# A change to a kernel

A Trainium2 kernel in raw Bass. Each change is traced through the code before it is run; then its result is given, and at the end why.

## The inputs

From the reference program:

~~~python
kernel_name = 'mk_xattn_ffn_d4_seqx_r8_e4fb69'
~~~

The reference program's inputs, by name, type and shape:

~~~text
x: float32 [64, 64, 128]
ctx_768: float32 [64, 64, 96]
L0_xattn_Wq: float32 [128, 1024]
L0_xattn_Wk: float32 [96, 1024]
L0_xattn_Wv: float32 [96, 1024]
L0_xattn_Wo: float32 [1024, 128]
L0_xattn_bo: float32 [128]
L0_ffn_w1: float32 [8, 128, 352]
L0_ffn_w3: float32 [8, 128, 352]
L0_ffn_w2: float32 [8, 352, 128]
L1_xattn_W_d2v: float32 [128, 96]
L1_xattn_b_d2v: float32 [128]
L1_xattn_W_img: float32 [128, 128]
L1_xattn_b_img: float32 [128]
L1_xattn_W_txt: float32 [128, 128]
L1_xattn_b_txt: float32 [128]
L1_xattn_W_att0: float32 [64, 128]
L1_xattn_b_att0: float32 [64]
L1_xattn_W_att1: float32 [64, 128]
L1_xattn_b_att1: float32 [64]
L1_xattn_W_f1: float32 [512, 256]
L1_xattn_b_f1: float32 [512]
L1_xattn_W_f2: float32 [128, 512]
L1_xattn_b_f2: float32 [128]
L1_ffn_W1: float32 [512, 128]
L1_ffn_b1: float32 [512]
L1_ffn_W2: float32 [128, 512]
L1_ffn_b2: float32 [128]
L2_xattn_wq: float32 [128, 128]
L2_xattn_bq: float32 [128]
L2_xattn_wk: float32 [96, 128]
L2_xattn_bk: float32 [128]
L2_xattn_wv: float32 [96, 128]
L2_xattn_bv: float32 [128]
L2_xattn_wo: float32 [128, 128]
L2_xattn_bo: float32 [128]
L2_ffn_w_ln1: float32 [128]
L2_ffn_w_ln2: float32 [128]
L2_ffn_W_kvd: float32 [128, 32]
L2_ffn_W_qd: float32 [128, 32]
L2_ffn_W_ku: float32 [32, 64]
L2_ffn_W_qu: float32 [32, 64]
L2_ffn_W_vu: float32 [32, 128]
L2_ffn_W_ropeq: float32 [32, 64]
L2_ffn_W_ropek: float32 [128, 64]
L2_ffn_W_o: float32 [128, 128]
L2_ffn_Wg_s: float32 [128, 128]
L2_ffn_Wu_s: float32 [128, 128]
L2_ffn_Wd_s: float32 [128, 128]
L2_ffn_Wg_r: float32 [7, 128, 128]
L2_ffn_Wu_r: float32 [7, 128, 128]
L2_ffn_Wd_r: float32 [7, 128, 128]
L2_ffn_W_router: float32 [128, 7]
L2_ffn_routing_bias: float32 [7]
L3_xattn_Wq: float32 [128, 1024]
L3_xattn_Wk: float32 [96, 1024]
L3_xattn_Wv: float32 [96, 1024]
L3_xattn_Wo: float32 [1024, 128]
L3_xattn_bo: float32 [128]
L3_ffn_W1: float32 [8, 128, 512]
L3_ffn_b1: float32 [8, 512]
L3_ffn_W2: float32 [8, 512, 128]
L3_ffn_b2: float32 [8, 128]
L3_ffn_Wr: float32 [128, 8]
L3_ffn_br: float32 [8]
~~~

## The kernel

This version passes the check below. Parts that the changes do not touch are left out, as marked.

~~~python
from contextlib import ExitStack
import concourse.bass as bass
from concourse import mybir
F32 = mybir.dt.float32
BF16 = mybir.dt.bfloat16
ALU = mybir.AluOpType
ACT = mybir.ActivationFunctionType
AX = mybir.AxisListType
RMAX = bass.bass_isa.ReduceOp.max
RADD = bass.bass_isa.ReduceOp.add
P = 128
D = 128
C = 96
BATCH, SEQ = 64, 64
# ... lines 15 to 25 left out
    def new(cls, nc, name):
        sem = nc.alloc_semaphore(name)
        cls.live.append(sem)
        return sem
# ... lines 30 to 35 left out
def after(eng, sem, count):
    if not isinstance(count, int) or count > 0:
        eng.wait_ge(sem, count)
# ... lines 39 to 51 left out
        def sb(name, shape, dt=F32):
            return ctx.enter_context(nc.sbuf_tensor(name, shape, dt))
        self.x = sb("x", [P, TILES, D])
        self.ctxT = sb("ctxT", [C + 1, TOK])
# ... lines 56 to 60 left out
        self.tmp = sb("tmp", [P, TILES])
# ... lines 62 to 65 left out
        self.ones = sb("ones", [P, P])
# ... lines 67 to 69 left out
        self.ps = [ctx.enter_context(nc.psum_tensor(f"bank{2 * i}_{2 * i + 1}", [P, 2, 512], F32))
                   for i in range(3)]
        self.r6 = ctx.enter_context(nc.psum_tensor("bank6", [P, 512], F32))
# ... lines 73 to 77 left out
        sem = self.load_even if side == "even" else self.load_odd
# ... lines 79 to 83 left out
    def __init__(self, nc, ctx, tag):
        self.chain = Signals.new(nc, f"{tag}_stat_step")
        self.root = Signals.new(nc, f"{tag}_root_ready")
        self.ready = Signals.new(nc, f"{tag}_rstd_ready")
def norm_stats_vector(dve, k, n, rms=False):
    me, mo = k.stats[:, :, 1], k.stats[:, :, 4]
    step = 0
    def link(ins):
        nonlocal step
        step += 1
        ins.then_inc(n.chain, 1)
        dve.wait_ge(n.chain, step)
# ... lines 96 to 117 left out
def norm_root_scalar(act, k, n, rms=False):
    act.wait_ge(n.chain, RMS_STEPS if rms else NORM_STEPS)
    act.activation(k.tmp2[:, :], k.var[:, :], ACT.Sqrt,
                   bias=0.0 if rms else k.eps[:, 0:1]).then_inc(n.root, 1)
# ... lines 122 to 127 left out
        self.k, self.kc, self.vc, self.scale = k, kc, vc, scale
        def sb(name, shape, dt=F32):
            return ctx.enter_context(nc.sbuf_tensor(f"{tag}_{name}", shape, dt))
        def sem(name):
            return Signals.new(nc, f"{tag}_{name}")
# ... lines 133 to 145 left out
        self.norm = NormSems(nc, ctx, tag)
# ... lines 147 to 153 left out
        self.shifted = sem("shifted")
# ... lines 155 to 158 left out
        self.turned = sem("turned")
# ... lines 160 to 164 left out
        self.updated = sem("updated")
        self.stats_done = sem("stats_done")
# ... lines 167 to 184 left out
        last = pe.transpose(a.T[:, p // 4, (p % 4) * P:(p % 4 + 1) * P],
                            a.prob[s % 2][:, 2 * p:2 * p + 2, :].rearrange("p h k -> p (h k)"),
                            a.k.ident[:, :])
# ... lines 188 to 203 left out
        last = pe.matmul(a.k.r6[:, 0:D], a.oT[:, h, :], a.wo[:, h, :], start=h == 0,
                         stop=h == H - 1 and bias is None)
    if bias is not None:
        last = pe.matmul(a.k.r6[:, 0:D], a.k.ones[0:1, :], bias, start=False, stop=True)
# ... lines 208 to 211 left out
        last = pe.transpose(a.k.r7[:, j * P:(j + 1) * P], a.xn[par][:, j, :], a.k.ident[:, :])
# ... lines 213 to 266 left out
        last = normalise(dve, a.k, a.xn[par][:, j:j + 1, :], m * 2 + j)
    last.then_inc(a.xn_ready, 1)
def copy_xnT_scalar(act, a, m, par, before=None):
# ... lines 270 to 275 left out
    def sb(name, shape):
        return ctx.enter_context(k.nc.sbuf_tensor(f"{tag}_{name}", shape, F32))
    class Fold:
        m = sb("m", [D, H, C])
        turned = [sb(f"turned{i}", [P, D + 2 * C]) for i in range(2)]
# ... lines 281 to 284 left out
        w_ready = Signals.new(k.nc, f"{tag}_w_ready")
# ... lines 286 to 299 left out
    wq, wk, wv, wo, _ = wide_weights(k)
# ... lines 301 to 369 left out
        bias = wide_weights(k)[4]
# ... lines 371 to 487 left out
QUAD = 4 * P
QUADS = TOK // QUAD
def linked(eng, sem):
    count = [0]
    def link(ins):
        count[0] += 1
        ins.then_inc(sem, 1)
        eng.wait_ge(sem, count[0])
    return link
# ... lines 497 to 499 left out
    def __init__(self, k, ctx, tag, rms=False, weight=None, xnT=None, xn_all=None):
        def sb(name, shape):
            return ctx.enter_context(k.nc.sbuf_tensor(f"{tag}_{name}", shape, F32))
        def sem(name):
            return Signals.new(k.nc, f"{tag}_{name}")
        self.k, self.rms, self.weight = k, rms, weight
        self.xnT = sb("xnT", [D, TOK]) if xnT is None else xnT
        self.groups = 2 if xn_all is None else QUADS
        self.xn = [sb(f"xn{i}", [P, 4, D]) for i in range(2)] if xn_all is None else [
            xn_all[:, 4 * n:4 * n + 4, :] for n in range(QUADS)]
        self.norm = NormSems(k.nc, ctx, tag)
        self.xn_ready = sem("xn_ready")
        self.turned = sem("turned")
        self.ready = sem("xnT_ready")
    def vector(self, dve):
        k = self.k
        norm_stats_vector(dve, k, self.norm, self.rms)
        for n in range(QUADS):
            if self.groups == 2:
                after(dve, self.turned, n - 1)
            for j in range(4):
                if self.rms:
                    last = dve.tensor_scalar(self.xn[n % self.groups][:, j, :], k.x[:, 4 * n + j, :],
                                             k.rstd[:, 4 * n + j:4 * n + j + 1], None, ALU.mult)
                else:
                    last = normalise(dve, k, self.xn[n % self.groups][:, j:j + 1, :], 4 * n + j)
            last.then_inc(self.xn_ready, 1)
    def tensor(self, pe, n):
        pe.wait_ge(self.xn_ready, n + 1)
        after(pe, self.ready, n - 1)
        bank = (self.k.r6, self.k.r7)[n % 2]
        for j in range(4):
            last = pe.transpose(bank[:, j * P:(j + 1) * P], self.xn[n % self.groups][:, j, :],
                                self.k.ident[:, :])
        last.then_inc(self.turned, 1)
# ... lines 535 to 551 left out
    w1, w3, w2 = ffn0_weights(k)
# ... lines 553 to 557 left out
def ffn0(k, load_next):
    nc = k.nc
    with ExitStack() as ctx:
        def sb(name, shape):
            return ctx.enter_context(nc.sbuf_tensor(f"l0f_{name}", shape, F32))
        def sem(name):
            return Signals.new(nc, f"l0f_{name}")
        tr = Turned(k, ctx, "l0f")
        w1, w3, w2 = ffn0_weights(k)
        gated = [sb(f"gated{i}", [P, QUAD]) for i in range(2)]
        hidden = [sb(f"hidden{i}", [P, QUAD]) for i in range(2)]
        gate_done, up_done = sem("gate_done"), sem("up_done")
        gated_ready, hidden_ready = sem("gated_ready"), sem("hidden_ready")
        down_done, down_ready = sem("down_done"), sem("down_ready")
        back_done, updated, stats_done = sem("back_done"), sem("updated"), sem("stats_done")
# ... lines 573 to 632 left out
        def _(dve):
# ... lines 634 to 640 left out
            for n in range(QUADS):
                dve.wait_ge(back_done, n + 1)
                xq = k.x[:, 4 * n:4 * n + 4, :].rearrange("p a d -> p (a d)")
# ... lines 644 to 648 left out
class Experts:
    def __init__(self, k, ctx, tag, xnT, experts, up, down, gated, bias1=None, bias2=None, weight=None):
        def sb(name, shape):
            return ctx.enter_context(k.nc.sbuf_tensor(f"{tag}_{name}", shape, F32))
        def sem(name):
            return Signals.new(k.nc, f"{tag}_{name}")
        self.k, self.xnT, self.experts, self.up, self.down = k, xnT, experts, up, down
        self.gated, self.bias1, self.bias2, self.weight = gated, bias1, bias2, weight
        self.chunks = 1 if gated else 4
        self.hidden = [sb(f"hidden{i}", [P, self.chunks, GT]) for i in range(2)]
        if gated:
            self.silu = [sb(f"silu{i}", [P, GT]) for i in range(2)]
            self.silu_ready = sem("silu_ready")
        self.up_done = sem("up_done")
        self.hidden_ready = sem("hidden_ready")
        self.down_done = sem("down_done")
        self.added = sem("added")
        self.stats_done = sem("stats_done")
    def loop(self, eng, unit):
        E = self.experts
        def pair(g0, static):
# ... lines 670 to 685 left out
    def tensor(self, pe):
        E = self.experts
        self.up_tensor(pe, 0, 0, 0, 0)
        def unit(v, g, e, par):
# ... lines 690 to 700 left out
            last.then_inc(self.down_done, 1)
        self.loop(pe, unit)
    def scalar(self, act):
        def unit(v, g, e, par):
# ... lines 705 to 712 left out
            for c in range(4):
                last = act.activation(self.hidden[par][:, c, :],
                                      banks[:, c // 2, (c % 2) * GT:(c % 2 + 1) * GT], ACT.Gelu,
                                      bias=self.bias1[:, 4 * e + c:4 * e + c + 1])
            last.then_inc(self.hidden_ready, 1)
        self.loop(act, unit)
    def vector(self, dve):
        k, E = self.k, self.experts
        def multiply(v, par):
# ... lines 722 to 724 left out
            dve.tensor_tensor(self.hidden[par][:, 0, :], self.silu[par][:, :], k.ps[par][:, 1, 0:GT],
                              ALU.mult).then_inc(self.hidden_ready, 1)
        if self.gated:
            multiply(0, 0)
        def unit(v, g, e, par):
            if self.gated and not (isinstance(v, int) and v == GROUPS * E - 1):
                multiply(v + 1, 1 - par)
            dve.wait_ge(self.down_done, v + 1)
# ... lines 733 to 737 left out
            else:
                for j in range(2):
                    xt = k.x[:, bass.ds(g * 2 + j, 1), :].rearrange("p a d -> p (a d)")
                    w = self.weight[:, bass.ds((g * 2 + j) * 8 + e, 1)]
                    last = dve.scalar_tensor_tensor(xt, k.ps[2][:, par, j * D:(j + 1) * D], w, xt,
                                                    ALU.mult, ALU.add)
                last.then_inc(self.added, 1)
            if e == E - 1:
# ... lines 746 to 748 left out
                        k.stats[:, bass.ds(g * 2 + j, 1), :].rearrange("p a d -> p (a d)"),
                        k.x[:, bass.ds(g * 2 + j, 1), :].rearrange("p a d -> p (a d)"))
# ... lines 751 to 784 stand in the diff
    return (w[:, 0:512].rearrange("p (c n) -> p c n", n=D), w[:, 512:1024],
            w[:, 1024:1028], w[0:1, 1028:1028 + D])
def load_ffn1(sp, k):
    w1, w2, b1, b2 = ffn1_weights(k)
    d = k.dram
    k.load(sp, "odd", w1, d["L1_ffn_W1"].rearrange("(c p) n -> p c n", p=P))
    k.load(sp, "odd", w2, d["L1_ffn_W2"])
# ... lines 792 to 794 left out
def ffn1(k, load_next):
    nc = k.nc
    with ExitStack() as ctx:
        def sb(name, shape):
            return ctx.enter_context(nc.sbuf_tensor(f"l1f_{name}", shape, F32))
        def sem(name):
            return Signals.new(nc, f"l1f_{name}")
        tr = Turned(k, ctx, "l1f")
        w1, w2, b1, b2 = ffn1_weights(k)
# ... lines 804 to 811 stand in the diff
        block = ctx.enter_context(nc.Block())
        @block.sync
        def _(sp):
# ... lines 815 to 824 stand in the diff
                last.then_inc(turned, 1)
# ... lines 826 to 828 left out
            pe.wait_ge(copied, 2)
            ex.tensor(pe)
        @block.scalar
        def _(act):
            norm_root_scalar(act, k, tr.norm)
            act.wait_ge(turned, 2)
            act.copy(up[:, 0, :], k.ps[0][:, 0, :]).then_inc(copied, 1)
            act.copy(down[:, 0, :, :].rearrange("p c n -> p (c n)"), k.ps[0][:, 1, :]).then_inc(copied, 1)
            for n in range(QUADS):
                tr.scalar(act, n)
# ... lines 839 to 849 stand in the diff
    def __init__(self, k, ctx, tag, experts):
        def sb(name, shape):
            return ctx.enter_context(k.nc.sbuf_tensor(f"{tag}_{name}", shape, F32))
        def sem(name):
            return Signals.new(k.nc, f"{tag}_{name}")
        self.k, self.E = k, experts
        self.index = sb("index", [P, TILES, experts])
        self.score = sb("score", [P, TILES, experts])
        self.soft = sb("soft", [P, TILES, experts])
        self.cand = sb("cand", [P, TILES, experts])
        self.hot = [sb(f"hot{i}", [P, TILES, experts]) for i in range(2)]
        self.top = [sb(f"top{i}", [P, TILES]) for i in range(2)]
        self.first = sb("first", [P, TILES])
        self.weight = sb("weight", [P, TILES * 8])
        self.index_ready = sem("index_ready")
        self.scored = sem("scored")
        self.ready = sem("score_ready")
        self.soft_ready = sem("soft_ready")
        self.step = sem("route_step")
        self.done = sem("routed")
    def tensor(self, pe, xnT, w, bias):
        for t in range(TILES):
            out = self.k.ps[2][:, 0, t * self.E:(t + 1) * self.E]
            pe.matmul(out, xnT[:, t * P:(t + 1) * P], w, start=True, stop=False)
            last = pe.matmul(out, self.k.ones[0:1, :], bias, start=False, stop=True)
        last.then_inc(self.scored, 1)
# ... lines 876 to 897 left out
def load_ffn3(sp, k):
    w1, w2, wr, br = ffn3_weights(k)
# ... lines 900 to 913 left out
class Places:
    def __init__(self, k, ctx, ro):
        def sb(name, shape, dt=F32):
            return ctx.enter_context(k.nc.sbuf_tensor(f"place_{name}", shape, dt))
        def sem(name):
            return Signals.new(k.nc, f"place_{name}")
        self.k, self.ro = k, ro
        self.before = sb("before", [P, P])
        self.not_first = sb("not_first", [P, E3, TILES])
        self.slot_index = sb("slot_index", [1, SLOTS, E3 - 1])
        self.count = sb("count", [P, E3, TILES])
# ... lines 925 to 949 left out
    def tensor(self, pe):
        pe.wait_ge(self.consts, 3)
        pe.wait_ge(self.chosen, 1)
        hot = self.ro.hot[0][:, :, :].rearrange("p t e -> p (t e)")
        n = TILES * E3
        pe.matmul(self.k.ps[2][:, 0, 0:n], self.before[:, :], hot, start=True, stop=True)
        pe.matmul(self.k.ps[2][:, 1, 0:n], self.k.ones[:, :], hot, start=True, stop=True).then_inc(
            self.counted, 1)
# ... lines 958 to 987 left out
def ffn3(k, out):
    nc = k.nc
    with ExitStack() as ctx:
        def sb(name, shape):
            return ctx.enter_context(nc.sbuf_tensor(f"l3f_{name}", shape, F32))
        def sem(name):
            return Signals.new(nc, f"l3f_{name}")
        w1, w2, wr, br = ffn3_weights(k)
# ... lines 996 to 999 left out
        rows = [sb(f"rows{i}", [P, D]) for i in range(4)]
        results = sb("results", [P, SLOTS, D])
        xsT = [sb(f"xsT{i}", [D, P]) for i in range(2)]
        hidden = [sb(f"hidden{i}", [P, F3]) for i in range(4)]
# ... lines 1004 to 1006 left out
        tr = Turned(k, ctx, "l3f", xn_all=xn)
# ... lines 1008 to 1013 left out
        up_done, biased, hidden_ready = sem("up_done"), sem("biased"), sem("hidden_ready")
        hidden_turned, hiddenT_ready = sem("hidden_turned"), sem("hiddenT_ready")
        down_done, result_ready, results_out = sem("down_done"), sem("result_ready"), sem("results_out")
        gathered = [sem(f"gathered{i}") for i in range(4)]
        updated, x_out = sem("updated"), sem("x_out")
# ... lines 1019 to 1137 left out
        def _(dve):
# ... lines 1139 to 1153 left out
            def bias(j, s):
# ... lines 1155 to 1164 left out
            def result(j, s):
                e = pl.of_slot(dve, j)
                dve.wait_ge(down_done, j + 1)
# ... lines 1168 to 1181 left out
            for n in range(4):
# ... lines 1183 to 1186 left out
                last.then_inc(updated, 1)
ROUND = 1.5 * 2.0 ** 23
F1X = 512
LINEARS = ("d2v", "img", "txt", "att0", "att1", "f1", "f2")
# ... lines 1191 to 1193 left out
    for name, rows, n in (("d2v", D, C), ("img", D, D), ("txt", D, D), ("att0", 64, D), ("att1", 64, D),
                          ("f1", D, 4 * 2 * D), ("f2", D, F1X), ("b_d2v", D, 1), ("b_img", D, 1),
                          ("b_txt", D, 1), ("b_att0", D, 1), ("b_att1", D, 1), ("b_f1", D, 4),
                          ("b_f2", 1, D)):
# ... lines 1198 to 1215 left out
class Rounding:
    INPUTS = ("ctx", "vis", "img", "x", "cat", "h")
    def __init__(self, k, tag, sb):
        self.k = k
        n = len(self.INPUTS)
        self.parts = sb("parts", [P, n, 32])
        self.peak = sb("peak", [P, n])
        self.top = sb("top", [P, n])
        self.scale = sb("scale", [P, n])
        self.inverse = sb("inverse", [P, n])
        self.out_scale = sb("out_scale", [P, 8])
# ... lines 1227 to 1232 stand in the diff
        return dve.tensor_reduce(self.parts[0:value.shape[0], i, n:n + 1], value, AX.X, ALU.max,
                                 apply_absolute_value=True)
    def scale_vector(self, dve, link, name, count, linears, w_scale):
        i = self.INPUTS.index(name)
        dve.tensor_reduce(self.peak[:, i:i + 1], self.parts[:, i, 0:count], AX.X, ALU.max).then_inc(
# ... lines 1238 to 1240 left out
        link(dve.tensor_scalar(self.scale[:, i:i + 1], self.top[:, i:i + 1], 1e-8, 1.0 / 127.0, ALU.max,
                               ALU.mult))
        link(dve.reciprocal(self.inverse[:, i:i + 1], self.scale[:, i:i + 1]))
        for name in linears:
# ... lines 1245 to 1260 stand in the diff
    loaded = k.loads["even"]
    with ExitStack() as outer:
        def keep(name, shape, dt=F32):
            return outer.enter_context(nc.sbuf_tensor(f"l1x_{name}", shape, dt))
        w_scale = keep("w_scale", [P, 8])
        f1T = keep("f1T", [P, 2, F1X], BF16)
        f2T = keep("f2T", [P, 4, D], BF16)
# ... lines 1268 to 1274 stand in the diff
            def sb(name, shape, dt=F32):
                return ctx.enter_context(nc.sbuf_tensor(f"l1x_{name}", shape, dt))
# ... lines 1277 to 1283 stand in the diff
                  for name in ("d2v", "img", "txt", "att0", "att1")}
            prob = [sb(f"prob{i}", [P, 4, SEQ]) for i in range(2)]
            padded = [sb(f"padded{i}", [P, 4, P]) for i in range(2)]
            probT = [sb(f"probT{i}", [P, 4, P]) for i in range(2)]
# ... lines 1288 to 1294 stand in the diff
            ready = {n: sem(f"{n}_ready") for n in names}
            round_ready = {n: sem(f"{n}_rounded") for n in ("ctx", "vis", "img", "x")}
            scored, top_ready, shifted = sem("scored"), sem("top_ready"), sem("shifted")
            exp_ready, total_ready, share_ready = sem("exp_ready"), sem("total_ready"), sem("share_ready")
            prob_ready, turned, probT_ready = sem("prob_ready"), sem("turned"), sem("probT_ready")
# ... lines 1300 to 1303 left out
            def quad(n):
                return slice(n * QUAD, (n + 1) * QUAD)
            @block.sync
            def _(sp):
# ... lines 1308 to 1316 stand in the diff
                for i, name in enumerate(("att0", "att1")):
                    for part in range(2):
# ... lines 1319 to 1328 left out
                last.then_inc(w_turned, 1)
                for n in range(QUADS):
                    tr.tensor(pe, n)
                pe.wait_ge(w_ready, 7)
                for name, src, banks in (("vis", "ctx", k.ps[0]), ("img", "vis", k.ps[1])):
                    rows, weight = (C, wT["d2v"]) if name == "vis" else (D, wT["img"])
                    for n in range(QUADS):
                        pe.wait_ge(round_ready[src], n + 1)
# ... lines 1337 to 1339 left out
                for n in range(QUADS):
                    pe.wait_ge(round_ready["img"], n + 1)
# ... lines 1342 to 1345 left out
                for n in range(QUADS):
                    pe.wait_ge(round_ready["x"], n + 1)
                    after(pe, ready["txt"], n - 1)
                    pe.matmul(k.ps[2][:, n % 2, :], wT["txt"][:, :], rounded[:, quad(n)], start=True,
                              stop=True).then_inc(done["txt"], 1)
                pe.wait_ge(ready["txt"], QUADS)
# ... lines 1352 to 1372 left out
                def turn(v):
# ... lines 1374 to 1378 left out
                    last.then_inc(turned, 1)
# ... lines 1380 to 1391 left out
                for v in range(len(units)):
# ... lines 1393 to 1395 left out
                        turn_keys(v + 1)
                        turn(v + 1)
                    weigh(v)
            @block.scalar
            def _(act):
                norm_root_scalar(act, k, tr.norm)
                act.wait_ge(w_turned, 1)
                act.copy(wT["d2v"][:, :], k.ps[0][0:C, 0, 0:D]).then_inc(w_ready, 1)
                act.copy(wT["img"][:, :], k.ps[0][:, 0, D:2 * D]).then_inc(w_ready, 1)
                act.copy(wT["txt"][:, :], k.ps[0][:, 0, 2 * D:3 * D]).then_inc(w_ready, 1)
                for j in range(2):
# ... lines 1407 to 1412 stand in the diff
                    i = LINEARS.index(linear)
                    for n in range(QUADS):
                        act.wait_ge(done[name], n + 1)
# ... lines 1416 to 1421 stand in the diff
                        act.wait_ge(done["key"], 2 * n + j + 1)
# ... lines 1423 to 1428 stand in the diff
                    act.activation(fused[:, quad(n)], k.ps[2][:, n % 2, :], ACT.Identity, bias=w["b_txt"],
                                   scale=rn.out_scale[:, i:i + 1]).then_inc(ready["txt"], 1)
                def copy_tokens(v):
                    act.wait_ge(keys_turned, v + 1)
                    after(act, weighed, v - 1)
                    act.copy(tokens[v % 2][:, :, :].rearrange("p a n -> p (a n)"), k.ps[2][:, 0, :]).then_inc(
                        tokens_ready, 1)
                def exp(v):
                    act.wait_ge(shifted, v + 1)
                    act.activation(prob[v % 2][:, :, :], prob[v % 2][:, :, :], ACT.Exp,
                                   scale=float(D) ** -0.5).then_inc(exp_ready, 1)
                def copy_probT(v):
                    act.wait_ge(turned, v + 1)
# ... lines 1442 to 1453 left out
                        copy_probT(v + 1)
            @block.vector
# ... lines 1456 to 1484 stand in the diff
                    link(dve.tensor_reduce(average[:, 8 * n:8 * n + 8],
                                           img[:, quad(n)].rearrange("p (b s) -> p b s", s=SEQ), AX.X,
                                           ALU.add))
# ... lines 1488 to 1504 stand in the diff
                    scores = k.ps[0][:, i, 0:4 * SEQ].rearrange("p (a n) -> p a n", n=SEQ)
                    dve.tensor_reduce(top[i][:, :], scores, AX.X, ALU.max).then_inc(top_ready, 1)
                    dve.wait_ge(top_ready, v + 1)
                    after(dve, prob_ready, 2 * v - 2)
                    dve.tensor_tensor(prob[i][:, :, :], scores, spread(top[i][:, :], SEQ),
                                      ALU.subtract).then_inc(shifted, 1)
                def divide(v):
                    i = v % 2
                    dve.wait_ge(exp_ready, v + 1)
                    dve.tensor_reduce(total[i][:, :], prob[i][:, :, :], AX.X, ALU.add).then_inc(total_ready, 1)
# ... lines 1515 to 1532 left out
            def _(pool):
# ... lines 1534 to 1537 left out
                for v in range(len(units)):
                    pool.wait_ge(share_ready, v + 1)
                    after(pool, turned, v - 1)
                    for b in range(2):
                        rows = slice(b * SEQ, (b + 1) * SEQ)
                        pool.tensor_tensor(padded[v % 2][rows, :, rows], prob[v % 2][rows, :, :],
                                           spread(share[v % 2][rows, :], SEQ), ALU.mult).then_inc(prob_ready, 1)
        with ExitStack() as ctx:
            def sb(name, shape, dt=F32):
                return ctx.enter_context(nc.sbuf_tensor(f"l1y_{name}", shape, dt))
# ... lines 1548 to 1559 stand in the diff
            def quad(n):
# ... lines 1561 to 1569 stand in the diff
                    avg = rounded_average[:, 8 * n:8 * n + 8].rearrange("p (b a) -> p b a", a=1).to_broadcast(
                        [P, 8, SEQ])
                    for pair in range(2):
                        after(pe, hidden_ready, 2 * n - 1 + pair)
                        for i in range(2):
                            cols = slice((2 * pair + i) * P, (2 * pair + i + 1) * P)
                            out = k.ps[pair][:, i, :]
                            pe.matmul(out, f1T[:, 0, cols], rounded[:, quad(n)], start=True, stop=False)
                            last = pe.matmul(out, f1T[:, 1, cols], avg, start=False, stop=True)
# ... lines 1579 to 1585 stand in the diff
                                             rounded_h[n % 2][:, c, j * P:(j + 1) * P], f2T[:, c, :],
                                             start=c == 0, stop=c == 3)
                    last.then_inc(down_done, 1)
# ... lines 1589 to 1595 stand in the diff
                        act.wait_ge(up_done, 2 * n + pair + 1)
                        for i in range(2):
                            c = 2 * pair + i
# ... lines 1599 to 1641 stand in the diff
                        last.then_inc(stats_done, 1)
# ... lines 1643 to 1648 stand in the diff
    def __init__(self, k, ctx, tag):
        def sb(name, shape):
            return ctx.enter_context(k.nc.sbuf_tensor(f"{tag}_{name}", shape, F32))
        self.q = k.odd[:, 4352:4352 + TOK]
        self.k = sb("k_all", [D, TOK])
        self.v = sb("v_all", [P, BATCH, VCOLS])
        self.own = sb("own", [P, H])
        self.parity = sb("parity", [P, 16])
        self.masks_in = Signals.new(k.nc, f"{tag}_masks_in")
        self.ones_ready = Signals.new(k.nc, f"{tag}_ones_ready")
# ... lines 1659 to 1661 left out
    def ones_gpsimd(self, pool):
        v = self.v[:, :, :].rearrange("p b (c n) -> p (b c) n", n=PAIR)
        for half_at in range(2):
            rows = slice(half_at * SEQ, (half_at + 1) * SEQ)
            for par in range(2):
                pool.memset(v[rows, :, 16 + par:17 + par], 1.0 if par == half_at else 0.0).then_inc(
# ... lines 1668 to 1672 left out
def narrow_attention(k, tag, nw, wo, bias, mask, load_next):
    nc = k.nc
    scale = 8.0 ** -0.5
    own_dve = 4
    with ExitStack() as ctx:
        def sb(name, shape):
            return ctx.enter_context(nc.sbuf_tensor(f"{tag}_{name}", shape, F32))
        def sem(name):
            return Signals.new(nc, f"{tag}_{name}")
# ... lines 1682 to 1693 left out
        scored, top_ready, shifted = sem("scored"), sem("top_ready"), sem("shifted")
        exp_ready, turned, probT_ready = sem("exp_ready"), sem("turned"), sem("probT_ready")
        weighed, share_ready, heads_ready = sem("weighed"), sem("share_ready"), sem("heads_ready")
        heads_turned, headsT_ready = sem("heads_turned"), sem("headsT_ready")
        projected, updated, stats_done = sem("projected"), sem("updated"), sem("stats_done")
        block = ctx.enter_context(nc.Block())
        AHEAD = 2
        def own(eng, u, s, hs, ready):
# ... lines 1702 to 1704 left out
            eng.tensor_tensor(keys[s % 2][:, hs, :], kt, spread(nw.own[:, hs], P), ALU.mult).then_inc(ready, 1)
# ... lines 1706 to 1709 left out
        def _(pe):
            def scores(u, s):
# ... lines 1712 to 1718 left out
                for j in range(2):
                    for b in range(2):
                        rows = slice(b * SEQ, (b + 1) * SEQ)
# ... lines 1722 to 1733 left out
            def weigh(t, s):
# ... lines 1735 to 1737 left out
                for p in range(H // 2):
                    for b in range(2):
                        rows = slice(b * SEQ, (b + 1) * SEQ)
# ... lines 1741 to 1756 left out
            def slot(t, s):
# ... lines 1758 to 1760 left out
                before = not (isinstance(t, int) and t == 0)
# ... lines 1762 to 1874 left out
            def sem(name):
                return Signals.new(nc, f"l2x_{name}")
# ... lines 1877 to 1940 left out
    for name, rows, n in (("kvd", D, L2), ("qd", D, L2), ("ku", L2, 64), ("qu", L2, 64), ("vu", L2, D),
                          ("ropeq", L2, 64), ("ropek", D, 64), ("o", D, D), ("router", D, 8),
                          ("ln1", D, 1), ("ln2", D, 1), ("bias", 1, 8)):
# ... lines 1944 to 1967 left out
    _, _, w = ffn2_weights(k)
# ... lines 1969 to 1973 left out
            def sb(name, shape):
                return ctx.enter_context(nc.sbuf_tensor(f"mla_{name}", shape, F32))
            def sem(name):
                return Signals.new(nc, f"mla_{name}")
# ... lines 1978 to 2104 left out
        tr = Turned(k, ctx, "l2f", rms=True, weight=w["ln2"])
# ... lines 2106 to 2157 left out
        norm = NormSems(nc, ctx, "l2n")
        y_ready = Signals.new(nc, "l2n_y_ready")
        stats_done = Signals.new(nc, "l2n_stats_done")
# ... lines 2161 to 2177 left out
        updated = Signals.new(nc, "l2e_updated")
        stats_done = Signals.new(nc, "l2e_stats_done")
# ... lines 2180 to 2220 left out
        def sem(name):
            return Signals.new(nc, name)
# ... lines 2223 to 2286 left out
        Signals.live = []
# ... lines 2288 to 2311 left out
    for name, value in {**inputs, **shape_constants()}.items():
# ... lines 2313 to 2320 left out
~~~

## The check

Each version is built for the chip and then run in the instruction-level simulator with its race detector on. The run must end, and the outputs must be finite and agree with the reference within bounds. A version can fail by a data race, a semaphore race, a deadlock, NaN or inf, wrong values, a read of memory that it has not written, or a refusal by the build. The simulator fills memory that was never written with NaN and refuses most reads of bytes that still belong to an earlier tile.

## Change 1, to the kernel above

~~~diff
--- before.py
+++ after.py
@@ -751,34 +751,45 @@
                 last.then_inc(self.stats_done, 1)
         self.loop(dve, unit)
 class Ternary:
-    def __init__(self, k, ctx, tag, floor, width):
+    def __init__(self, k, ctx, tag, floor, weights):
         def sb(name, shape):
             return ctx.enter_context(k.nc.sbuf_tensor(f"{tag}_{name}", shape, F32))
-        self.k, self.floor = k, floor
-        self.sums = sb("tern_sums", [P, 1])
-        self.scale = sb("tern_scale", [P, 1])
-        self.cut = sb("tern_cut", [P, 2])
-        self.low = sb("tern_low", [P, width])
+        self.k, self.floor, self.weights = k, floor, weights
+        self.sums = sb("tern_sums", [P, len(weights)])
+        self.cut = sb("tern_cut", [P, 2, len(weights)])
+        self.low = [sb(f"tern_low{i}", [P, w.shape[1]]) for i, w in enumerate(weights)]
         self.sums_ready = Signals.new(k.nc, f"{tag}_tern_sums")
         self.total_done = Signals.new(k.nc, f"{tag}_tern_total")
-        self.step = Signals.new(k.nc, f"{tag}_tern_step")
-        self.count = 0
-    def tensor(self, pe, rows):
-        self.count += 1
-        pe.wait_ge(self.sums_ready, self.count)
-        pe.matmul(self.k.ps[2][:, 1, 0:1], self.k.ones[0:rows, :], self.sums[0:rows, :], start=True,
+        self.made = Signals.new(k.nc, f"{tag}_tern_made")
+    def tensor(self, pe):
+        pe.wait_ge(self.sums_ready, 1)
+        pe.matmul(self.k.ps[2][:, 1, 0:len(self.weights)], self.k.ones[:, :], self.sums[:, :], start=True,
                   stop=True).then_inc(self.total_done, 1)
-def ternary_vector(dve, tn, nth, link, w, out, size, scale_out):
-    rows, n = w.shape
-    dve.tensor_reduce(tn.sums[0:rows, :], w, AX.X, ALU.add, apply_absolute_value=True).then_inc(
-        tn.sums_ready, 1)
-    dve.wait_ge(tn.total_done, nth + 1)
-    link(dve.tensor_scalar(scale_out, tn.k.ps[2][:, 1, 0:1], 1.0 / size, tn.floor, ALU.mult, ALU.max))
-    link(dve.tensor_scalar(tn.cut[:, 0:1], scale_out, 0.5, None, ALU.mult))
-    link(dve.tensor_scalar(tn.cut[:, 1:2], scale_out, -0.5, None, ALU.mult))
-    link(dve.tensor_scalar(tn.low[0:rows, 0:n], w, tn.cut[0:rows, 1:2], None, ALU.is_lt))
-    link(dve.scalar_tensor_tensor(out, w, tn.cut[0:rows, 0:1], tn.low[0:rows, 0:n], ALU.is_gt,
-                                  ALU.subtract))
+    def vector(self, dve, link, scales):
+        n = len(self.weights)
+        link(dve.memset(self.sums[:, :], 0.0))
+        for i, w in enumerate(self.weights):
+            last = dve.tensor_reduce(self.sums[0:w.shape[0], i:i + 1], w, AX.X, ALU.add,
+                                     apply_absolute_value=True)
+        last.then_inc(self.sums_ready, 1)
+        dve.wait_ge(self.total_done, 1)
+        for i, w in enumerate(self.weights):
+            last = dve.tensor_scalar(scales[:, i:i + 1], self.k.ps[2][:, 1, i:i + 1],
+                                     1.0 / (w.shape[0] * w.shape[1]),
+                                     self.floor, ALU.mult, ALU.max)
+        link(last)
+        for i, factor in enumerate((0.5, -0.5)):
+            last = dve.tensor_scalar(self.cut[:, i, :], scales[:, 0:n], factor, None, ALU.mult)
+        link(last)
+        for i, w in enumerate(self.weights):
+            rows = w.shape[0]
+            last = dve.tensor_scalar(self.low[i][0:rows, :], w, self.cut[0:rows, 1, i:i + 1], None, ALU.is_lt)
+        link(last)
+        for i, w in enumerate(self.weights):
+            rows = w.shape[0]
+            last = dve.scalar_tensor_tensor(w, w, self.cut[0:rows, 0, i:i + 1], self.low[i][0:rows, :],
+                                            ALU.is_gt, ALU.subtract)
+        last.then_inc(self.made, 1)
 F1 = 512
 def ffn1_weights(k):
     w = k.odd
@@ -804,8 +815,9 @@
         up = sb("up", [D, 1, F1])
         down = sb("down", [P, 1, 4, D])
         scales = sb("scales", [P, 2])
-        tn = Ternary(k, ctx, "l1f", 1e-8, F1)
-        turned, copied, made = sem("weights_turned"), sem("weights_ready"), sem("ternary_made")
+        weights = (w1.rearrange("p c n -> p (c n)"), w2)
+        tn = Ternary(k, ctx, "l1f", 1e-8, weights)
+        step, turned, copied = sem("step"), sem("weights_turned"), sem("weights_ready")
         ex = Experts(k, ctx, "l1f", tr.xnT, 1, up, down, False, bias1=b1,
                      bias2=b2.rearrange("p (e n) -> p e n", e=1))
         loaded = k.loads["odd"]
@@ -815,10 +827,9 @@
             load_next(sp)
         @block.tensor
         def _(pe):
-            tn.tensor(pe, P)
-            tn.tensor(pe, P)
-            for i, w in enumerate((w1.rearrange("p c n -> p (c n)"), w2)):
-                pe.wait_ge(made, i + 1)
+            tn.tensor(pe)
+            pe.wait_ge(tn.made, 1)
+            for i, w in enumerate(weights):
                 for c in range(4):
                     last = pe.transpose(k.ps[0][:, i, c * P:(c + 1) * P], w[:, c * P:(c + 1) * P],
                                         k.ident[:, :])
@@ -839,11 +850,9 @@
             ex.scalar(act)
         @block.vector
         def _(dve):
-            link = linked(dve, tn.step)
+            link = linked(dve, step)
             dve.wait_ge(k.load_odd, loaded)
-            for i, w in enumerate((w1.rearrange("p c n -> p (c n)"), w2)):
-                ternary_vector(dve, tn, i, link, w, w, F1 * D, scales[:, i:i + 1])
-                dve.sem_inc(made, 1)
+            tn.vector(dve, link, scales)
             tr.vector(dve)
             ex.vector(dve)
 class Router:
@@ -1227,6 +1236,12 @@
         self.peaks_ready = Signals.new(k.nc, f"{tag}_round_peaks")
         self.top_ready = Signals.new(k.nc, f"{tag}_round_top")
         self.step = Signals.new(k.nc, f"{tag}_scale_step")
+        self.round = sb("round", [P, 1])
+        self.tmp = [sb(f"round_tmp{i}", [P, QUAD]) for i in range(2)]
+        self.scaled = Signals.new(k.nc, f"{tag}_scaled")
+        self.shifted = {}
+        for name in self.INPUTS:
+            self.shifted[name] = Signals.new(k.nc, f"{tag}_shifted_{name}")
         self.done = 0
     def peak_vector(self, dve, name, n, value):
         i = self.INPUTS.index(name)
@@ -1245,16 +1260,20 @@
             j = LINEARS.index(name)
             link(dve.tensor_tensor(self.out_scale[:, j:j + 1], self.scale[:, i:i + 1],
                                    w_scale[:, j:j + 1], ALU.mult))
+        dve.sem_inc(self.scaled, 1)
     def gpsimd(self, pool, names):
         for n, name in enumerate(names):
             i = self.INPUTS.index(name)
             pool.wait_ge(self.peaks_ready, n + 1)
             pool.partition_all_reduce(self.top[:, i:i + 1], self.peak[:, i:i + 1], P, RMAX).then_inc(
                 self.top_ready, 1)
-    def round_vector(self, dve, link, name, out, value, tmp):
+    def shift_scalar(self, act, name, out, value):
         i, rows = self.INPUTS.index(name), value.shape[0]
-        link(dve.tensor_scalar(tmp, value, self.inverse[0:rows, i:i + 1], ROUND, ALU.mult, ALU.add))
-        return dve.tensor_scalar(out, tmp, -ROUND, 127.0, ALU.add, ALU.min)
+        act.activation(out, value, ACT.Identity, bias=self.round[0:rows, :],
+                       scale=self.inverse[0:rows, i:i + 1]).then_inc(self.shifted[name], 1)
+    def round_vector(self, dve, name, n, out, shifted):
+        dve.wait_ge(self.shifted[name], n + 1)
+        return dve.tensor_scalar(out, shifted, -ROUND, 127.0, ALU.add, ALU.min)
 def attention1(k, load_next):
     nc = k.nc
     w = attention1_weights(k)
@@ -1268,7 +1287,6 @@
         rounded = keep("rounded", [P, TOK], BF16)
         average = keep("average", [P, BATCH])
         rounded_average = keep("rounded_average", [P, BATCH], BF16)
-        tmp = keep("tmp", [P, QUAD])
         rn = Rounding(k, "l1x", keep)
         fused = keep("fused", [D, TOK])
         with ExitStack() as ctx:
@@ -1277,7 +1295,7 @@
             def sem(name):
                 return Signals.new(nc, f"l1x_{name}_")
             tr = Turned(k, ctx, "l1x", xnT=fused)
-            tn = Ternary(k, ctx, "l1x", 1e-5, 4 * 2 * D)
+            tn = Ternary(k, ctx, "l1x", 1e-5, [w[name] for name in LINEARS])
             keys = [sb(f"keysT{j}", [D, TOK]) for j in range(2)]
             vis, img = keys
             wT = {name: sb(f"{name}T", [C if name == "d2v" else D, D], BF16)
@@ -1288,7 +1306,7 @@
             tokens = [sb(f"tokens{i}", [P, 4, P]) for i in range(2)]
             top, total, share = ([sb(f"{n}{i}", [P, 4]) for i in range(2)] for n in ("top", "total", "share"))
             zeroed = sem("zeroed")
-            made, w_turned, w_ready = sem("made"), sem("w_turned"), sem("w_ready")
+            w_turned, w_ready = sem("w_turned"), sem("w_ready")
             step = sem("step")
             names = ("vis", "img", "key", "txt")
             done = {n: sem(f"{n}_done") for n in names}
@@ -1308,9 +1326,8 @@
                 load_next(sp)
             @block.tensor
             def _(pe):
-                for _ in LINEARS:
-                    tn.tensor(pe, P)
-                pe.wait_ge(made, len(LINEARS))
+                tn.tensor(pe)
+                pe.wait_ge(tn.made, 1)
                 for i, name in enumerate(("d2v", "img", "txt")):
                     n = C if name == "d2v" else D
                     pe.transpose(k.ps[0][0:n, 0, i * D:(i + 1) * D], w[name], k.ident[:, :])
@@ -1407,6 +1424,16 @@
                     act.copy(wT[f"att{j}"][:, :], k.ps[0][:, 1, j * D:(j + 1) * D]).then_inc(w_ready, 1)
                 act.copy(f1T[:, :, :], k.ps[1][:, :, :]).then_inc(w_ready, 1)
                 act.copy(f2T[:, :, :].rearrange("p c n -> p (c n)"), k.ps[2][:, 0, :]).then_inc(w_ready, 1)
+                def shift(nth, name, value, before):
+                    act.wait_ge(rn.scaled, nth)
+                    rows = value.shape[0]
+                    for n in range(QUADS):
+                        if n >= 2:
+                            act.wait_ge(round_ready[name], n - 1)
+                        elif before is not None:
+                            act.wait_ge(round_ready[before], QUADS - 1 + n)
+                        rn.shift_scalar(act, name, rn.tmp[n % 2][0:rows, :], value[:, quad(n)])
+                shift(1, "ctx", k.ctxT[0:C, :], None)
                 for n in range(QUADS):
                     tr.scalar(act, n)
                 for name, out, linear, banks in (("vis", vis, "d2v", k.ps[0]), ("img", img, "img", k.ps[1])):
@@ -1416,6 +1443,7 @@
                         act.activation(out[:, quad(n)], banks[:, n % 2, :], ACT.Identity,
                                        bias=w[f"b_{linear}"], scale=rn.out_scale[:, i:i + 1]).then_inc(
                                            ready[name], 1)
+                    shift(2 if name == "vis" else 3, name, out, "ctx" if name == "vis" else "vis")
                 for n in range(QUADS):
                     for j in range(2):
                         i = LINEARS.index(f"att{j}")
@@ -1423,6 +1451,7 @@
                         act.activation(keys[j][:, quad(n)], k.ps[j][:, n % 2, :], ACT.Identity,
                                        bias=w[f"b_att{j}"], scale=rn.out_scale[:, i:i + 1]).then_inc(
                                            ready["key"], 1)
+                shift(4, "x", fused, "img")
                 i = LINEARS.index("txt")
                 for n in range(QUADS):
                     act.wait_ge(done["txt"], n + 1)
@@ -1456,29 +1485,22 @@
             def _(dve):
                 link = linked(dve, step)
                 dve.wait_ge(k.load_even, loaded)
-                sizes = {"d2v": D * C, "img": D * D, "txt": D * D, "att0": 64 * D, "att1": 64 * D,
-                         "f1": F1X * 2 * D, "f2": F1X * D}
-                for i, name in enumerate(LINEARS):
-                    ternary_vector(dve, tn, i, link, w[name], w[name], sizes[name], w_scale[:, i:i + 1])
-                    dve.sem_inc(made, 1)
-                    if name == "txt":
-                        link(dve.memset(tn.sums[:, :], 0.0))
+                tn.vector(dve, link, w_scale)
+                link(dve.memset(rn.round[:, :], ROUND))
                 link(dve.memset(rn.parts[:, :, :], 0.0))
                 link(rn.peak_vector(dve, "ctx", 0, k.ctxT[0:C, :]))
                 rn.scale_vector(dve, link, "ctx", 1, ("d2v",), w_scale)
                 for n in range(QUADS):
-                    rn.round_vector(dve, link, "ctx", rounded[0:C, quad(n)], k.ctxT[0:C, quad(n)],
-                                    tmp[0:C, :]).then_inc(round_ready["ctx"], 1)
-                    dve.wait_ge(round_ready["ctx"], n + 1)
+                    rn.round_vector(dve, "ctx", n, rounded[0:C, quad(n)], rn.tmp[n % 2][0:C, :]).then_inc(
+                        round_ready["ctx"], 1)
                 tr.vector(dve)
                 for n in range(QUADS):
                     dve.wait_ge(ready["vis"], n + 1)
                     link(rn.peak_vector(dve, "vis", n, vis[:, quad(n)]))
                 rn.scale_vector(dve, link, "vis", QUADS, ("img",), w_scale)
                 for n in range(QUADS):
-                    rn.round_vector(dve, link, "vis", rounded[:, quad(n)], vis[:, quad(n)],
-                                    tmp[:, :]).then_inc(round_ready["vis"], 1)
-                    dve.wait_ge(round_ready["vis"], n + 1)
+                    rn.round_vector(dve, "vis", n, rounded[:, quad(n)], rn.tmp[n % 2][:, :]).then_inc(
+                        round_ready["vis"], 1)
                 for n in range(QUADS):
                     dve.wait_ge(ready["img"], n + 1)
                     link(rn.peak_vector(dve, "img", n, img[:, quad(n)]))
@@ -1488,17 +1510,15 @@
                 link(dve.tensor_scalar(average[:, :], average[:, :], 1.0 / SEQ, None, ALU.mult))
                 rn.scale_vector(dve, link, "img", QUADS, ("att0", "att1"), w_scale)
                 for n in range(QUADS):
-                    rn.round_vector(dve, link, "img", rounded[:, quad(n)], img[:, quad(n)],
-                                    tmp[:, :]).then_inc(round_ready["img"], 1)
-                    dve.wait_ge(round_ready["img"], n + 1)
+                    rn.round_vector(dve, "img", n, rounded[:, quad(n)], rn.tmp[n % 2][:, :]).then_inc(
+                        round_ready["img"], 1)
                 dve.wait_ge(tr.ready, QUADS)
                 link(rn.peak_vector(dve, "x", 0, fused[:, :]))
                 rn.scale_vector(dve, link, "x", 1, ("txt",), w_scale)
                 for n in range(QUADS):
                     dve.wait_ge(done["key"], 2 * n + 2)
-                    rn.round_vector(dve, link, "x", rounded[:, quad(n)], fused[:, quad(n)],
-                                    tmp[:, :]).then_inc(round_ready["x"], 1)
-                    dve.wait_ge(round_ready["x"], n + 1)
+                    rn.round_vector(dve, "x", n, rounded[:, quad(n)], rn.tmp[n % 2][:, :]).then_inc(
+                        round_ready["x"], 1)
                 def softmax(v):
                     i = v % 2
                     dve.wait_ge(scored, v + 1)
@@ -1548,12 +1568,15 @@
             def sem(name):
                 return Signals.new(nc, f"l1y_{name}")
             hidden = sb("hidden", [P, 4, TOK])
-            bias = sb("bias", [P, 4, D])
+            shifted_average = sb("shifted_average", [P, BATCH])
+            bias = sb("bias", [P, D])
             step, cat_rounded, average_rounded = sem("step"), sem("cat_rounded"), sem("average_rounded")
             up_done, hidden_ready, h_rounded = sem("up_done"), sem("hidden_ready"), sem("h_rounded")
-            down_done, scaled, updated, stats_done = sem("down_done"), sem("scaled"), sem("updated"), sem("stats_done")
+            down_done, updated, stats_done = sem("down_done"), sem("updated"), sem("stats_done")
+            biased = sem("biased")
             bias_done, bias_ready = sem("bias_done"), sem("bias_ready")
             rn.peaks_ready, rn.top_ready, rn.done = sem("peaks_ready"), sem("top_ready"), 0
+            rn.scaled = sem("scaled_")
             rounded_h = [rounded[:, i * 4 * QUAD:(i + 1) * 4 * QUAD].rearrange("p (c n) -> p c n", c=4)
                          for i in range(2)]
             block = ctx.enter_context(nc.Block())
@@ -1561,9 +1584,7 @@
                 return slice(n * QUAD, (n + 1) * QUAD)
             @block.tensor
             def _(pe):
-                for j in range(4):
-                    last = pe.matmul(k.r6[:, j * D:(j + 1) * D], k.ones[0:1, :], w["b_f2"], start=True, stop=True)
-                last.then_inc(bias_done, 1)
+                pe.matmul(k.r6[:, 0:D], k.ones[0:1, :], w["b_f2"], start=True, stop=True).then_inc(bias_done, 1)
                 pe.wait_ge(average_rounded, 1)
                 for n in range(QUADS):
                     pe.wait_ge(cat_rounded, n + 1)
@@ -1579,7 +1600,7 @@
                         last.then_inc(up_done, 1)
                 for n in range(QUADS):
                     pe.wait_ge(h_rounded, n + 1)
-                    after(pe, scaled, n - 1)
+                    after(pe, updated, n - 1)
                     for j in range(4):
                         for c in range(4):
                             last = pe.matmul(k.ps[2][:, n % 2, j * D:(j + 1) * D],
@@ -1589,7 +1610,12 @@
             @block.scalar
             def _(act):
                 act.wait_ge(bias_done, 1)
-                act.copy(bias[:, :, :].rearrange("p a n -> p (a n)"), k.r6[:, :]).then_inc(bias_ready, 1)
+                act.copy(bias[:, :], k.r6[:, 0:D]).then_inc(bias_ready, 1)
+                act.wait_ge(rn.scaled, 1)
+                rn.shift_scalar(act, "cat", shifted_average[:, :], average[:, :])
+                for n in range(QUADS):
+                    after(act, cat_rounded, n - 1)
+                    rn.shift_scalar(act, "cat", rn.tmp[n % 2][:, :], fused[:, quad(n)])
                 s = LINEARS.index("f1")
                 for n in range(QUADS):
                     for pair in range(2):
@@ -1599,43 +1625,41 @@
                             last = act.activation(hidden[:, c, quad(n)], k.ps[pair][:, i, :], ACT.Relu,
                                                   bias=w["b_f1"][:, c:c + 1], scale=rn.out_scale[:, s:s + 1])
                         last.then_inc(hidden_ready, 1)
+                act.wait_ge(rn.scaled, 2)
+                for n in range(QUADS):
+                    rn.shift_scalar(act, "h", hidden[:, :, quad(n)], hidden[:, :, quad(n)])
             @block.vector
             def _(dve):
                 link = linked(dve, step)
                 link(rn.peak_vector(dve, "cat", 0, fused[:, :]))
                 link(rn.peak_vector(dve, "cat", 1, average[:, :]))
                 rn.scale_vector(dve, link, "cat", 2, ("f1",), w_scale)
-                rn.round_vector(dve, link, "cat", rounded_average[:, :], average[:, :],
-                                tmp[:, 0:BATCH]).then_inc(average_rounded, 1)
-                dve.wait_ge(average_rounded, 1)
-                for n in range(QUADS):
-                    rn.round_vector(dve, link, "cat", rounded[:, quad(n)], fused[:, quad(n)],
-                                    tmp[:, :]).then_inc(cat_rounded, 1)
-                    dve.wait_ge(cat_rounded, n + 1)
+                rn.round_vector(dve, "cat", 0, rounded_average[:, :], shifted_average[:, :]).then_inc(
+                    average_rounded, 1)
+                for n in range(QUADS):
+                    rn.round_vector(dve, "cat", n + 1, rounded[:, quad(n)], rn.tmp[n % 2][:, :]).then_inc(
+                        cat_rounded, 1)
                 for n in range(QUADS):
                     for pair in range(2):
                         dve.wait_ge(hidden_ready, 2 * n + pair + 1)
                         for i in range(2):
-                            link(rn.peak_vector(dve, "h", 4 * n + 2 * pair + i,
-                                                hidden[:, 2 * pair + i, quad(n)]))
+                            last = rn.peak_vector(dve, "h", 4 * n + 2 * pair + i,
+                                                  hidden[:, 2 * pair + i, quad(n)])
+                link(last)
                 rn.scale_vector(dve, link, "h", 32, ("f2",), w_scale)
-                dve.wait_ge(bias_ready, 1)
+                dve.wait_ge(biased, QUADS)
                 s = LINEARS.index("f2")
                 for n in range(QUADS + 1):
                     if n < QUADS:
                         after(dve, down_done, n - 1)
-                        last = rn.round_vector(dve, link, "h", rounded_h[n % 2], hidden[:, :, quad(n)],
-                                               hidden[:, :, quad(n)])
-                        last.then_inc(h_rounded, 1)
+                        rn.round_vector(dve, "h", n, rounded_h[n % 2], hidden[:, :, quad(n)]).then_inc(
+                            h_rounded, 1)
                     if n >= 1:
                         m = n - 1
                         dve.wait_ge(down_done, m + 1)
-                        dve.scalar_tensor_tensor(tmp[:, :], k.ps[2][:, m % 2, :], rn.out_scale[:, s:s + 1],
-                                                 bias[:, :, :].rearrange("p a n -> p (a n)"), ALU.mult,
-                                                 ALU.add).then_inc(scaled, 1)
-                        dve.wait_ge(scaled, m + 1)
                         xq = k.x[:, 4 * m:4 * m + 4, :].rearrange("p a d -> p (a d)")
-                        dve.tensor_tensor(xq, xq, tmp[:, :], ALU.add).then_inc(updated, 1)
+                        dve.scalar_tensor_tensor(xq, k.ps[2][:, m % 2, :], rn.out_scale[:, s:s + 1], xq,
+                                                 ALU.mult, ALU.add).then_inc(updated, 1)
                         dve.wait_ge(updated, m + 1)
                         for j in range(4):
                             last = dve.bn_stats(k.stats[:, 4 * m + j, :], k.x[:, 4 * m + j, :])
@@ -1643,6 +1667,11 @@
             @block.gpsimd
             def _(pool):
                 rn.gpsimd(pool, ("cat", "h"))
+                pool.wait_ge(bias_ready, 1)
+                bias4 = bias[:, :].rearrange("p (a n) -> p a n", a=1).to_broadcast([P, 4, D])
+                for n in range(QUADS):
+                    xq = k.x[:, 4 * n:4 * n + 4, :]
+                    pool.tensor_tensor(xq, xq, bias4, ALU.add).then_inc(biased, 1)
 PAIR = 18
 VCOLS = H // 2 * PAIR
 class Narrow:
~~~

### Trace

1. Hunks in the diff's order.
 - `Ternary`: `sums` becomes [P, n], `cut` [P, 2, n], `low` one tile per weight. `scale`, `step` and `count` go; a `made` semaphore comes. One matmul into `ps[2][:, 1, 0:n]` replaces n matmuls, and `vector` batches the work.
 - `ffn1`: uses the batched form, with `step` and `tn.made`.
 - `Rounding`: adds `round` [P,1], two `tmp` tiles [P,512], `scaled` and six `shifted` semaphores; `scale_vector` ends in `dve.sem_inc(self.scaled, 1)`. The shift moves to `shift_scalar` on the scalar engine; `round_vector` waits for it.
 - `attention1`, first block: `tmp` and `made` removed; `shift(1..4, ...)` calls added to the scalar program; vector loops lose their self-waits.
 - `attention1`, second block: `bias` shrinks to [P, D], `shifted_average` and `biased` appear, `scaled` is removed, `rn.scaled` is renewed. The vector update goes straight into `k.x`, and gpsimd adds the bias to `k.x`.

2. `Ternary.vector` statistics. `link(dve.memset(self.sums[:, :], 0.0))` is awaited before the reduces, so for att0 and att1, with 64 rows each, rows 64 to 127 hold 0. Seven reduces follow, and `last.then_inc(self.sums_ready, 1)` marks the last; the Trainium skill calls the VectorE queue strict FIFO, so the increment on the seventh follows the other six. PE waits for 1 and multiplies ones by [P,7] into seven columns. The sizes are 128*96, 128*128 twice, 64*128 twice, 128*1024 and 128*512, equal to the removed table (`F1X * 2 * D` = 131072). This closes.

3. `Ternary.vector` thresholds. Scales are written to `scales[:, 0:7]` in `w_scale` [P, 8], then `link(last)`. Both `cut` halves come next, then `link(last)`; all `low`, then `link(last)`; then the in-place compare and subtract. Each stage waits before its result is read. Is `made` early? It rides on the last compare, so PE's `pe.wait_ge(tn.made, 1)` covers all the weights. In `ffn1` n = 2 and the same order holds. PE's later transposes write `ps[0]`, not the `ps[2]` total. Closed.

4. New operands of `shift_scalar`. `self.round[0:rows, :]` is [rows,1], and `scale=self.inverse[0:rows, i:i + 1]` has the form of the existing `scale=rn.out_scale[:, i:i + 1]`. Who writes `round` first? `link(dve.memset(rn.round[:, :], ROUND))` completes before any `sem_inc(self.scaled, 1)`, and `shift` starts with `act.wait_ge(rn.scaled, nth)`. `inverse` is likewise linked before that increment. Numerically ScalarE rounds once in a fused multiply-add, where the old code multiplied and then added on VectorE; only near-ties can differ.

5. Counting `scaled`: ctx gives 1, vis 2, img 3, x 4, matching `shift(1`, `shift(2 if name == "vis" else 3` and `shift(4`. The `tmp` slots: for n = 0, 1 with a predecessor, `QUADS - 1 + n` is 7 and 8, so the predecessor's rounds of slots 0 (n = 6) and 1 (n = 7) are done. For n = 2 the wait is `round_ready >= 1`, and for n = 7 it is 6, which is the round of n = 5 in slot 1. Slot reuse closes.

6. Does the scalar program ever reach `shift(1, "ctx", ...)`? Its printed start is `norm_root_scalar(act, k, tr.norm)`, then `act.wait_ge(w_turned, 1)` and the weight copies; `shift(1, "ctx", k.ctxT[0:C, :], None)` comes after them. `norm_root_scalar` opens with `act.wait_ge(n.chain, RMS_STEPS if rms else NORM_STEPS)`. Here `tr = Turned(k, ctx, "l1x", xnT=fused)`, so `rms` is False and the wait is for `NORM_STEPS` on `l1x_stat_step`.

7. Who raises that chain? `norm_stats_vector` does, in `ins.then_inc(n.chain, 1)`, and `Turned.vector` calls it as its first act. In the vector program of `attention1`, `tr.vector(dve)` stands after the loop `for n in range(QUADS): rn.round_vector(dve, "ctx", n, ...)`. So at that loop the chain is 0, unless something else increments it; the semaphore belongs to this `NormSems`, and no printed line elsewhere increments it.

8. First trip of that loop, n = 0: `dve.wait_ge(self.shifted[name], n + 1)` asks `l1x_shifted_ctx >= 1`. Its only increment is `.then_inc(self.shifted[name], 1)` in `shift_scalar`, which the scalar engine issues behind the step-6 wait. The scalar engine waits for `l1x_stat_step`, from vector instructions that stand behind the vector wait. Each engine runs its own stream in order, so neither moves.

9. Is there an escape? The vector engine can get as far as the loop: tn needs PE's total, `scale_vector` needs the gpsimd all-reduce, and neither needs the scalar engine on the printed lines. The scalar program has no earlier `shift`, and `norm_root_scalar` was not moved by the diff. The old `round_vector` did both operations on the vector engine, so the old ctx loop finished without the scalar engine. The new wait closes the cycle. `NORM_STEPS` itself is not printed, but the norm is computed through linked steps that the root depends on, so it is above 0.

10. vis and img, for completeness. `shift(2, "vis")` comes after the scalar engine has issued all eight vis evacuations, and the vector engine peaks them before `scaled` = 2. For img the evacuations use `round_ready["vis"]` through PE, behind the vis shifts. These orders fit together once the first obstacle is left aside.

11. Second block. The cat shifts count 1 for the average and 2 to 9 for the quads, matching `round_vector(dve, "cat", n + 1, ...)`. `after(act, cat_rounded, n - 1)` protects both `tmp` slots. The `h` shift writes `hidden` in place after `scaled` = 2, by which time `link(last)` has completed all the peaks.

12. Bias on gpsimd: operands `k.x` and `bias` are SBUF, legal for it. `bias` is copied before `bias_ready`, and `dve.wait_ge(biased, QUADS)` holds all eight adds ahead of the vector updates of `k.x`. PE's `after(pe, updated, n - 1)` now frees `ps[2]` after the update reads it. No fault here.

13. Space and names. The `low` tiles of `l1x` grow from 4096 to 8576 bytes and `tmp` by 2048 bytes; the full total cannot be formed. New names such as `l1x_scaled`, `l1x_shifted_ctx` and `l1y_scaled_` do not collide on the printed lines.

14. Weighing: one fault is certain on every schedule. The scalar engine waits at `norm_root_scalar` for statistics that the vector engine computes only after the ctx rounding, and that rounding waits for the scalar engine's shift. No later part of `attention1` is reached, so the forecast is a deadlock.

Verdict before the run: it deadlocks (chance of passing: 3 in 100).

### Result

The version deadlocked.

~~~text
DeadlockException: Deadlock detected!
simulate(): machine quiescent with 54 timeline(s) still parked — deadlock:
  core 0 I-3061: parked on SemWait { wait: SyncWait { sync_type: semaphore, id: 115, ant_name: Some("l1x_xn_ready"), wait_mode: sem_ge_imm, wait_value: Some(1), wait_reg: None }, receive_overhead_ns: 29 }
  core 0 I-3641: parked on SemWait { wait: SyncWait { sync_type: semaphore, id: 112, ant_name: Some("l1x_stat_step"), wait_mode: sem_ge_imm, wait_value: Some(7), wait_reg: None }, receive_overhead_ns: 8 }
[cut]
~~~

## Trying a fix

Steps 6 to 9 found it: I-3641 is the root wait for `l1x_stat_step` at 7; I-3061, `l1x_xn_ready` at 1, is downstream. The rest is cut. The root must follow the ctx shifts; moving `tr.vector` instead would also require moving `tr.scalar`.

~~~diff
--- before.py
+++ after.py
@@ -1416,5 +1416,4 @@
             @block.scalar
             def _(act):
-                norm_root_scalar(act, k, tr.norm)
                 act.wait_ge(w_turned, 1)
                 act.copy(wT["d2v"][:, :], k.ps[0][0:C, 0, 0:D]).then_inc(w_ready, 1)
@@ -1435,4 +1434,5 @@
                         rn.shift_scalar(act, name, rn.tmp[n % 2][0:rows, :], value[:, quad(n)])
                 shift(1, "ctx", k.ctxT[0:C, :], None)
+                norm_root_scalar(act, k, tr.norm)
                 for n in range(QUADS):
                     tr.scalar(act, n)
~~~

The weight copies and ctx shifts need only the ternary weights, `scaled` at 1 and the ctx rounds, none of which needs the root. After eight rounds the vector engine computes the statistics, and the root then stands ready before `tr.scalar`. No count or tile changes. The remaining risk is a second fault in the later shifts, the second block or `ffn1`, which this run never reached; their printed waits fit together. Chance of passing: 86 in 100.

The patched version passed the check.

The run confirms that the cycle is gone and that the outputs, with the later shifts, the second block and `ffn1` now reached, agree with the reference within the bounds; no hunk was tested alone, and the patched version was not run on a chip. The patch cures the fault by reordering, adds no wait and keeps the whole change. It gives up no overlap, since the statistics already stood behind the ctx rounds. Another order, which was not run, puts `tr.vector` before those rounds and `shift(1, ...)` after the `tr.scalar` loop.

## Why change 1 failed

The deciding rule, from the code and the Trainium skill, is that each engine has its own instruction stream, and a wait holds what follows it in that stream. The passing kernel was protected because its `round_vector` did both operations on the vector engine, so the ctx loop reached `tr.vector` without the scalar engine. A chip would hang too; not run.

The trace in hindsight. The forecast was right, and for the right cause; steps 6 to 8 decided it. Step 3's "PE's later transposes write `ps[0]`" holds for the weight transposes of `ffn1` but not for all of those of `attention1`: `act.copy(f1T[:, :, :], k.ps[1][:, :, :])` and the f2T copy from `k.ps[2][:, 0, :]` show that results also go to `ps[1]` and `ps[2]` bank 0. The total lies in `ps[2][:, 1, 0:n]`, another bank, so the close still holds. Step 9 inferred `NORM_STEPS` above 0, since its value is left out; the message gives 7. The patched version, which keeps the rest of the change, settles step 13's space sum and steps 10 to 12 for the simulator.

To carry over. When work moves from one engine to another, check every wait that stands ahead of it in the new engine's program, and ask whether its increment comes only after the first engine's wait for the moved work.
